# A change to a kernel

A Trainium2 kernel in raw Bass. Each change is traced through the code before it is run; then its result is given, and at the end why.

## The inputs

From the reference program:

~~~python
kernel_name = 'mk_conv_seq_d2_conv_nhwc128_r2_6e53fd'
~~~

The reference program's inputs, by name, type and shape:

~~~text
x: float32 [1, 256, 256, 64]
L0_conv_mask: float32 [1, 256, 256]
L0_conv_ln_w: float32 [64]
L0_conv_ln_b: float32 [64]
L0_conv_W_ap: float32 [64, 64]
L0_conv_b_ap: float32 [64]
L0_conv_W_ag: float32 [64, 64]
L0_conv_b_ag: float32 [64]
L0_conv_W_bp: float32 [64, 64]
L0_conv_b_bp: float32 [64]
L0_conv_W_bg: float32 [64, 64]
L0_conv_b_bg: float32 [64]
L0_conv_W_z: float32 [64, 64]
L0_conv_b_z: float32 [64]
L1_conv_ln1_w: float32 [64]
L1_conv_ln1_b: float32 [64]
L1_conv_left1: float32 [64, 64]
L1_conv_left2: float32 [64, 64]
L1_conv_right1: float32 [64, 64]
L1_conv_right2: float32 [64, 64]
L1_conv_ln2_w: float32 [64]
L1_conv_ln2_b: float32 [64]
L1_conv_out_w: float32 [64, 64]
L1_conv_gate: float32 [64, 64]
~~~

## The kernel

This version passes the check below. Parts that the changes do not touch are left out, as marked.

~~~python
from contextlib import ExitStack
import concourse.bass as bass
from concourse import mybir
F32 = mybir.dt.float32
BF16 = mybir.dt.bfloat16
ALU = mybir.AluOpType
ACT = mybir.ActivationFunctionType
P = 128
C = 64
N = 256
HALVES = N // P
EPS = 1e-5
ROOT_C = C ** 0.5
GUESS = float(0x5f375a86 - (1 << 30) - (1 << 22))
ROOT_FACTOR = 1.5 * ROOT_C
I32 = mybir.dt.int32
COLS = 8
STEPS = P // COLS
GRP = 16
GROUPS = P // GRP
CHUNKS = HALVES * GROUPS
CG = 8
GROUPS_C = C // CG
RING = 4
START = 4
def after(n):
    return START + 1 + n
QUADRANTS = [("z", 0, 0), ("z", 1, 0), ("z", 0, 1), ("z", 1, 1),
             ("x", 0, 0), ("x", 1, 0), ("x", 1, 1), ("x", 0, 1),
             ("p", 1, 1), ("p", 1, 0), ("p", 0, 0), ("p", 0, 1)]
X_BASE, P_BASE, LAST_BASE, M_END = 4 * STEPS, 8 * STEPS, 11 * STEPS, 12 * STEPS
def step(m):
    kind, rh, ch = QUADRANTS[m // STEPS]
    return kind, rh, ch, COLS * (m % STEPS)
def chunk_of(k):
    gens = [(0, "rhs", "col", 0), (0, "lhs", "row", 0), (0, "lhs", "row", 1), (0, "rhs", "col", 1)]
    if k < 4 * CHUNKS:
        layer, op, kind, half = gens[k // CHUNKS]
        i = k % CHUNKS
    elif k < 6 * CHUNKS:
        layer, op, kind, half = 1, ("lhs", "rhs")[k % 2], "row", 1
        i = (k - 4 * CHUNKS) // 2
    else:
        layer, op, kind, half = 1, ("rhs", "lhs")[k // CHUNKS - 6], "row", 0
        i = k % CHUNKS
    return layer, op, kind, half, i % GROUPS, i // GROUPS
DIRECT = CHUNKS
K_END = 8 * CHUNKS
LOAD_OF = {}
# ... lines 50 to 56 left out
FIRST_OF = {}
LAST_OF = {_k: _k for _k in range(DIRECT)}
# ... lines 59 to 61 left out
NEEDS = [2 * CHUNKS, 3 * CHUNKS, 4 * CHUNKS, 4 * CHUNKS, 6 * CHUNKS, 7 * CHUNKS, 8 * CHUNKS, 8 * CHUNKS]
RESTORED = {3: "lhs", 7: "rhs"}
UNITS = 2 * GROUPS_C
Z_LAGS = dict(load=-2, stats=0, centre=1, norm=2, high=2, low=3, turn_x=3, xt=4,
              col=4, store=5, project=4, gates=5, make=6)
X_LAGS = dict(turn=0, turn_out=0, mix=1, load=1, add=2, keep=3, stats=3, centre=5,
              norm=5, high=5, low=6, turn_x=7, xt=7, store=8, project=0, gates=0, make=1)
P_LAGS = dict(stats=-3, centre=-1, norm=0, turn=0, turn_out=1, mix=1, spread=-2,
              gate=0, gate_out=2, scale=2, load=2, residual=3, store=4, gate_load=-4, project=0, gates=1, make=1)
LATE_Z_LAGS = dict(Z_LAGS, turn_x=4, xt=5, col=5, store=6)
LAGS = {
    "z": Z_LAGS,
    "last z": LATE_Z_LAGS,
    "z in contraction": LATE_Z_LAGS,
    "second half": dict(LATE_Z_LAGS, project=0, gates=0, make=1, load=-4),
    "x with chunks": X_LAGS,
    "x alone": dict(X_LAGS, load=0, add=1, keep=2, stats=2, centre=4, norm=4, high=4,
                    low=5, turn_x=6, xt=6, store=7),
    "x every other tick": dict(X_LAGS, stats=4, centre=8, norm=8, high=8, low=9,
                               turn_x=10, xt=10, store=11),
    "p with chunks": P_LAGS,
    "p in contraction": dict(P_LAGS, gate_out=1, spread=-1, gate_load=-4),
    "p alone": dict(P_LAGS, gate_out=1, spread=-1, gate_load=-4),
}
def schedule():
    ticks = []
    def tick(phase, m=None, halves=(), unit=None, spill=None):
        ticks.append((phase, m, tuple(halves), unit, spill))
    def contraction(q, steps={}, spills={}):
        for u in range(UNITS):
            tick("z in contraction", steps.get(u), unit=(q, u), spill=spills.get(u))
# ... lines 93 to 101 left out
        tick("x with chunks", X_BASE + n, [64 + 2 * n, 65 + 2 * n])
    contraction(1)
    for n in range(STEPS):
        tick("x with chunks", X_BASE + STEPS + n, [96 + 2 * n, 97 + 2 * n])
    contraction(2)
    for n in range(STEPS):
        tick("x alone", X_BASE + 2 * STEPS + n)
    contraction(3)
    for n in range(2 * STEPS):
        tick("x every other tick", X_BASE + 3 * STEPS + n // 2 if n % 2 == 0 else None,
             [128 + 2 * n, 129 + 2 * n], spill=(1, 0, (n - 20) // 3) if n in (20, 23, 26, 29) else None)
    contraction(4, {}, {2 * n: (1, 1, n) for n in range(4)})
    for n in range(STEPS):
        tick("p with chunks", P_BASE + n, [192 + 2 * n, 193 + 2 * n])
# ... lines 116 to 128 left out
Z_LATE = 56
OTHERS_AT = 7
TICKS = schedule()
T_END = len(TICKS)
def due_stages():
    steps, halves, of_half = {}, {}, {}
    for t, (phase, m, hs, _, _) in enumerate(TICKS):
        for stage, lag in LAGS.get(phase, {}).items():
            if stage in ("project", "gates", "make"):
                for h in hs:
                    halves.setdefault((stage, t + lag), []).append(h)
                    of_half[(stage, h)] = t + lag
            elif m is not None:
                steps.setdefault((stage, t + lag), []).append(m)
                of_half[(stage, "step", m)] = t + lag
    return steps, halves, of_half
DUE_STEPS, DUE_HALVES, TICK_OF = due_stages()
def due(stage, t, kinds="zxp"):
    return [m for m in DUE_STEPS.get((stage, t), []) if step(m)[0] in kinds]
def due_halves(stage, t):
    return DUE_HALVES.get((stage, t), [])
def unit_at(t):
    return TICKS[t][3] if 0 <= t < T_END else None
MASK_FIRST, FIRST_MASKS = 22, 3 * C // 4
def first_masks_at(t):
    return range(max(0, t - MASK_FIRST), min(FIRST_MASKS, t - MASK_FIRST + 1))
VECTOR_MASKS = {0: ("lhs", 1, 2), 1: ("lhs", 0, 2), 2: ("rhs", 0, 2)}
EARLY = range(DIRECT + GROUPS, DIRECT + GROUPS + 6)
def ring_before(n):
    return n - 8 if n in (DIRECT + 14, DIRECT + 15) else n - 2
def ring_uses(n):
    return (n - DIRECT) // 2 + 1 - (3 if n >= DIRECT + 14 else 0)
def load_tick(n):
    layer, _, kind, half, group, other = chunk_of(FIRST_OF[n])
    last = 2 * STEPS + STEPS - 1 if n in EARLY else 0
    if kind == "row":
        last = STEPS * (QUADRANTS.index(("z" if layer == 0 else "x", half, other)) + 1) - 1
    else:
        last = X_BASE - 1
    stored = TICK_OF[("store", "step", last)]
    if n in EARLY:
        return stored + (n - EARLY[0]) // 2
    free = TICK_OF[("project", 2 * LAST_OF[ring_before(n)] + 1)]
    return max(stored, free)
LOADS_AT = {}
for _n in sorted(FIRST_OF):
    LOADS_AT.setdefault(load_tick(_n), []).append(_n)
def count_groups():
    groups, before = 0, {}
    for _, _, halves, unit, _ in TICKS:
        for h in halves:
            before[h] = groups
        if unit and unit[1] % 2:
            groups += 1
    return before
GROUPS_BEFORE = count_groups()
def first_after_contraction(h):
    return GROUPS_BEFORE[h] != GROUPS_BEFORE.get(h - 2, 0)
def centre_on_pool(m):
    return m < P_BASE
def triangle_layers(nc, x, mask, ln_w, ln_b, W_ap, b_ap, W_ag, b_ag, W_bp, b_bp, W_bg, b_bg,
# ... lines 190 to 192 left out
    xt_dram = [nc.dram_tensor(f"xt{n}", [HALVES, P, GROUPS, N, GRP], BF16).ap() for n in range(2)]
    xcol_dram = nc.dram_tensor("xcol", [HALVES, P, P, P], BF16).ap()
    x1_dram = nc.dram_tensor("x1", [N, N, C], F32).ap()
    spill_dram = [nc.dram_tensor(f"spill{n}", [P, HALVES, C, P], F32).ap() for n in range(2)]
    with ExitStack() as ctx:
        def sb(name, shape, dt=F32):
            return ctx.enter_context(nc.sbuf_tensor(name, shape, dt))
        def sem(name):
            return ctx.enter_context(nc.semaphore(name))
        operand = {"lhs": sb("lhs", [P, HALVES, C, P]), "rhs": sb("rhs", [P, HALVES, C, P])}
        quad = sb("quad", [P, P, C])
        last_quad = operand["lhs"][:, 0].rearrange("p c j -> p (c j)").rearrange(
            "p (g j c) -> p j g c", g=GROUPS_C, c=CG)
        chunk = sb("chunk", [P, 2, P * GRP], BF16)
        sig = sb("sig", [P, 2, C, COLS])
        masks = sb("masks", [P, 2, HALVES, N])
        mask_kj, mask_ki = masks[:, 0], masks[:, 1]
        xin = sb("xin", [P, RING, COLS, C])
        xc = sb("xc", [P, 2, COLS, C])
        split = sb("split", [P, 2, COLS, 2, C], BF16)
        gt = split[:, :, :, :, :].bitcast(F32).rearrange("p b t a c -> p b t (a c)")
        xt = sb("xt", [P, 2, GROUPS, GRP, GRP], BF16)
# ... lines 215 to 218 left out
        stats = sb("stats", [P, 4, COLS, 3])
        rstd = sb("rstd", [P, 2, 2, COLS])
        minus_var, guess, term = (sb(name, [P, 2, COLS]) for name in ("minus_var", "guess", "term"))
        ident = sb("ident", [P, P])
        ident_b = sb("ident_b", [P, P], BF16)
        ones_b = sb("ones_b", [P, P], BF16)
        w_lhs = [sb(f"w_lhs{n}", [P, 2, 2 * C], BF16) for n in range(2)]
        w_rhs = [sb(f"w_rhs{n}", [P, 2, 2 * C], BF16) for n in range(2)]
        w_gate = sb("w_gate", [P, 2, C], BF16)
        w_out = [sb(f"w_out{n}", [P, P]) for n in range(2)]
        bz_rows = sb("bz_rows", [P, C], BF16)
        ln2 = sb("ln2", [P, 2])
        banks = [ctx.enter_context(nc.psum_tensor(f"bank{n}", [P, 2, 512], F32)) for n in range(2)]
        ps_t = ctx.enter_context(nc.psum_tensor("ps_t", [P, COLS // 2, P], F32))
        ps_w = ctx.enter_context(nc.psum_tensor("ps_w", [P, COLS, C], F32))
        ps_x = ctx.enter_context(nc.psum_tensor("ps_x", [P, 2, COLS, P], BF16))
        ps_g = [ps_x[:, n].bitcast(F32).rearrange("p t c -> p (t c)").rearrange(
# ... lines 236 to 245 left out
        gchunk_landed = [sem(f"gchunk_landed{n}") for n in range(2)]
        gate_spread = sem("gate_spread")
        xt_stored = [sem(f"xt_stored{n}") for n in range(2)]
        col_done = sem("col_done")
        col_stored = [sem(f"col_stored{n}") for n in range(4)]
        spilled = [[sem(f"spilled{n}{kh}") for kh in range(HALVES)] for n in range(2)]
        restored = [sem(f"restored{n}") for n in range(2)]
        stats_done, newton, rooted = sem("stats_done"), sem("newton"), sem("rooted")
        centred_v, centred_p = sem("centred_v"), sem("centred_p")
        normed_v, normed_p, high_done, low_done = sem("normed_v"), sem("normed_p"), sem("high_done"), sem("low_done")
        x_turned, xt_done = sem("x_turned"), sem("xt_done")
        projected, gated, made = sem("projected"), sem("gated"), sem("made")
        masked_p, masked_v = sem("masked_p"), sem("masked_v")
        contracted, quad_done = sem("contracted"), sem("quad_done")
        turned, turned_out = sem("turned"), sem("turned_out")
# ... lines 261 to 263 left out
        def centred_by(m):
            return (centred_p, after(m)) if m < P_BASE else (centred_v, after(m - P_BASE))
        def normed_by(m):
            return (normed_v, after(m)) if m < X_BASE else (normed_p, after(m - X_BASE))
        def roots_of(pair):
            if OTHERS_AT + 5 <= 2 * pair < X_BASE:
                return ps_w[:, pair % 2, 0:2 * COLS].rearrange("p (s t) -> p s t", s=2)
            return rstd[:, pair % 2]
        def root_of(m):
            return roots_of(m // 2)[:, m % 2]
        scratch = quad[:, :, :].rearrange("p j c -> p (j c)")
        at = [0]
        def temp(rows, width):
            at[0] += width
            assert at[0] <= 6144
            return scratch[0:rows, at[0] - width:at[0]]
        staged = [scratch[:, 6144 + 512 * n:6144 + 512 * (n + 1)].bitcast(BF16) for n in range(4)]
        sig_staged = [sig[:, n].rearrange("p c t -> p (c t)").bitcast(BF16) for n in range(2)]
        SIG_STAGED = Z_LATE
        def col_buffer(m):
            if m < 2 * STEPS:
                return chunk[:, (m // 2) % 2, P * COLS * (m % 2):P * COLS * (m % 2 + 1)]
            if m < SIG_STAGED:
                return staged[m % 4]
            return sig_staged[m % 2]
# ... lines 289 to 306 left out
        PAIRED = X_BASE + 2 * STEPS + 1
        opair_2 = masks[:, 0].rearrange("p h n -> p (h n)").rearrange("p (n k) -> p n k", k=P)
        def opair_of(m):
            return opair_2 if PAIRED <= m < P_BASE and m % 2 else opair[:, :, :]
        def pairs_of_buffers(m):
            return 2 if PAIRED <= m < P_BASE else 1
        def gchunk_of(w):
            return gchunk if w < CHUNKS else chunk[:, w % 2]
        def column(v):
            return v.rearrange("(c a) -> c a", a=1)
        def row(v):
            return v.rearrange("(a c) -> a c", a=1)
        def set_loads(n):
            dst, wg, wv, bg, bv, layer = sets[n]
            todo = [(raw[n][:, 0:C], wg)]
            if wv is not None:
                todo.append((raw[n][:, C:2 * C], wv))
            if bg is not None:
                todo += [(bias_row[n][:, 0:C], row(bg)), (bias_row[n][:, C:2 * C], row(bv))]
            return todo
        def norm_loads(n):
            w, b = ((ln_w, ln_b), (ln1_w, ln1_b))[n]
            return [(norm_w[n], column(w)), (norm_b[n], column(b))]
        FIRST_SET, OTHER_SETS = 1, (0, 2, 3, 4)
# ... lines 331 to 333 left out
        act_loads = set_loads(2) + set_loads(3) + set_loads(4)
        for n, v in enumerate((ln2_w, ln2_b)):
            act_loads += [(ln2[h * C:(h + 1) * C, n:n + 1], column(v)) for h in range(2)]
        act_loads.append((bz, row(b_z).broadcast_to([P, C])))
        loads_diag = [(w_out[n][h * C:(h + 1) * C, h * C:(h + 1) * C], w)
                      for n, w in enumerate((W_z, out_w)) for h in range(2)]
        FIRST_LOADED = 16 * len(first_loads)
        LOADED = 16 * (len(loads) + len(act_loads) + len(loads_diag))
        def by_group(columns):
            return columns.rearrange("p (g j r) -> p j g r", g=GROUPS, r=GRP)
        def by_vector(columns):
            return columns.rearrange("p (j g r) -> p j g r", g=GROUPS, r=GRP)
        block = ctx.enter_context(nc.Block())
        @block.sync
        def _(sp):
            for s in x_stored:
                sp.sem_inc(s, 16)
            def load_x(m):
                kind, rh, ch, c0 = step(m)
                sp.wait_ge(*centred_by(m - RING))
                if m - RING >= X_BASE:
                    sp.wait_ge(x_stored[m % RING], 16 * ((m - RING - X_BASE) // RING + 2))
                if m == P_BASE:
                    for n in range(RING):
                        sp.wait_ge(x_stored[n], 16 * (4 * STEPS // RING + 1))
                src = x1_dram if kind == "p" else x3
                sp.dma_start(xin[:, m % RING], src[rh * P:(rh + 1) * P, ch * P + c0:ch * P + c0 + COLS, :]
                             ).then_inc(x_landed[m % RING], 16)
# ... lines 362 to 382 left out
            def load_gate(m):
                _, rh, ch, c0 = step(m)
                w = (m - P_BASE) // 2
                if w == 0:
                    for b in range(2):
                        sp.wait_ge(xt_stored[b], 16 * 32)
                if w == CHUNKS:
                    sp.wait_ge(projected, after(2 * K_END - 1))
                sp.wait_ge(gate_spread, after(w - 1 if w < CHUNKS else w - 2))
                sp.dma_start(gchunk_of(w).rearrange("p (g j r) -> p g j r", g=GROUPS, r=GRP),
                             xt_dram[1][rh, :, :, ch * P + c0:ch * P + c0 + GRP, :]
                             ).then_inc(gchunk_landed[w % 2], 16)
            def store_x(m):
                _, rh, ch, c0 = step(m)
                sp.wait_ge(added, after(m - X_BASE))
                sp.dma_start(x1_dram[rh * P:(rh + 1) * P, ch * P + c0:ch * P + c0 + COLS, :],
                             xin[:, m % RING]).then_inc(x_stored[m % RING], 16)
            def store_xt(m):
                kind, rh, ch, c0 = step(m)
                pair = m // 2
                sp.wait_ge(xt_done, after(m))
                sp.dma_start(xt_dram[kind == "x"][rh, :, :, ch * P + c0 - COLS:ch * P + c0 + COLS, :],
                             xt[:, pair % 2]).then_inc(xt_stored[pair % 2], 16)
            def store_cols(m):
                _, rh, _, c0 = step(m)
                sp.wait_ge(col_done, after(m))
                sp.dma_start(xcol_dram[rh, :, c0:c0 + COLS, :],
                             col_buffer(m).rearrange("p (j r) -> p j r", r=P)
                             ).then_inc(col_stored[m % 4], 16)
            def store_out(m):
                _, rh, ch, c0 = step(m)
                sp.wait_ge(summed, after(m - P_BASE))
                sp.dma_start(out3[rh * P:(rh + 1) * P, ch * P + c0:ch * P + c0 + COLS, :],
                             xin[:, m % RING]).then_inc(x_stored[m % RING], 16)
            def spill(layer, kh, part):
                if layer == 0:
                    if kh == 0:
                        sp.wait_ge(masked_p, 2 * C // 4 + C // 16 * (part + 1))
                    else:
                        sp.wait_ge(masked_v, UNITS // 4 * (part + 1))
                else:
                    sp.wait_ge(made, after(2 * (NEEDS[4] - (0 if kh else CHUNKS)) - 1))
                cs = slice(C // 4 * part, C // 4 * (part + 1))
                sp.dma_start(spill_dram[layer][:, kh, cs, :],
                             operand["lhs" if layer == 0 else "rhs"][:, kh, cs, :]
                             ).then_inc(spilled[layer][kh], 16)
            def restore(layer, group):
                q = 2 if layer == 0 else 6
                if group == 0:
                    for kh in range(HALVES):
                        sp.wait_ge(spilled[layer][kh], 16 * 4)
                sp.wait_ge(contracted, after(GROUPS_C * q + group))
                cs = slice(CG * group, CG * (group + 1))
                sp.dma_start(operand["lhs" if layer == 0 else "rhs"][:, :, cs, :],
                             spill_dram[layer][:, :, cs, :]).then_inc(restored[layer], 16)
            for m in range(RING):
                load_x(m)
            for dst, src in first_loads:
                sp.dma_start(dst, src).then_inc(first_loaded, 16)
            for dst, src in loads:
                sp.dma_start(dst, src).then_inc(loaded, 16)
            sp.wait_ge(zeroed, 1)
            for dst, src in loads_diag:
                sp.dma_start(dst, src).then_inc(loaded, 16)
            for t in range(T_END):
                for m in due("load", t):
# ... lines 449 to 471 left out
        @block.gpsimd
        def _(pool):
            g = nc.gpsimd
            for s in (centred_p, summed, normed_p):
                pool.sem_inc(s, START)
            g.memset(ident[:, :], 0.0).then_inc(idents, 1)
            for n in range(2):
                last = g.memset(w_out[n][:, :], 0.0)
            last.then_inc(zeroed, 1)
            g.memset(ones_b[:, :], 1.0).then_inc(idents, 1)
            pool.wait_ge(idents, 2)
            g.affine_select(out=ident[:, :], in_=ident[:, :], compare_op=ALU.not_equal, fill=1.0,
                            base=0, pattern=[[-1, P]], channel_multiplier=1).then_inc(idents, 1)
            def mask_operand(n):
                kh, c = n // (C // 4) % 2, 4 * (n % (C // 4))
                op, table = ("rhs", mask_kj) if n < 2 * C // 4 else ("lhs", mask_ki)
                if n == 0:
                    pool.wait_ge(ready, 2)
                if c == 0:
                    pool.wait_ge(made, after(CHUNKS * (n // (C // 4) + 1) - 1))
                part = operand[op][:, kh, c:c + 4, :]
                g.tensor_tensor(part, part, table[:, kh, 0:P].unsqueeze(1).broadcast_to([P, 4, P]),
                                ALU.mult).then_inc(masked_p, 1)
            def centre(m):
                h = m % 2
                pool.wait_ge(stats_done, after(m))
                pool.wait_ge(low_done, after(m - 2))
                g.tensor_tensor(xc[:, h, :, 1:], xin[:, m % RING, :, 1:],
                                stats[:, m % 4, :, 1:2].broadcast_to([P, COLS, C - 1]),
                                ALU.subtract).then_inc(centred_p, 1)
            def normalise(m):
                h, lo = m % 2, 0 if m >= P_BASE else 1
                pool.wait_ge(*centred_by(m))
                pool.wait_ge(rooted, after(m // 2))
                g.tensor_tensor(xc[:, h, :, lo:], xc[:, h, :, lo:],
                                root_of(m).unsqueeze(2).broadcast_to([P, COLS, C - lo]),
                                ALU.mult).then_inc(normed_p, 1)
            def add_residual(m):
                pool.wait_ge(scaled, after(m - P_BASE))
                pool.wait_ge(x_landed[m % RING], 16 * (m // RING + 1))
                g.tensor_tensor(xin[:, m % RING], xin[:, m % RING], gt[:, m % 2], ALU.add
                                ).then_inc(summed, 1)
            for t in range(T_END):
                for n in first_masks_at(t):
                    mask_operand(n)
                for m in due("centre", t, "zx"):
                    centre(m)
                for m in due("norm", t, "xp"):
                    normalise(m)
                for m in due("residual", t):
                    add_residual(m)
        @block.scalar
        def _(act):
            a = nc.scalar
            for s in (high_done, xt_done, col_done, gated, quad_done, turned_out, gate_sig,
                      gate_spread):
                act.sem_inc(s, START)
            for dst, src in act_loads:
                act.dma_start(dst, src).then_inc(loaded, 16)
            act.wait_ge(idents, 3)
            def gates(h):
                s = h % 2
                act.wait_ge(projected, after(h))
                act.wait_ge(made, after(h - 2))
                if h in (64, 65):
                    act.wait_ge(col_stored[s], 16 * STEPS // 2)
                    act.wait_ge(col_stored[s + 2], 16 * STEPS // 2)
                v = banks[s][:, :, :].rearrange("p b (t c) -> p c (b t)", c=2 * C)
                a.activation(sig[:, s], v[:, 0:C, :], ACT.Sigmoid).then_inc(gated, 1)
            def high(m):
                h = m % 2
                act.wait_ge(*normed_by(m))
                act.wait_ge(x_turned, after(m - 2))
                a.activation(split[:, h, :, 0, 1:], xc[:, h, :, 1:], ACT.Copy
                             ).then_inc(high_done, 1)
            def turn_out(m):
                o = m - X_BASE
                act.wait_ge(turned, after(o))
                act.wait_ge(mixed, after(o - pairs_of_buffers(m)))
                if m == PAIRED:
                    act.wait_ge(masked_v, 3 * UNITS)
                if m < P_BASE:
                    a.activation(opair_of(m), ps_t[:, :, :], ACT.Copy).then_inc(turned_out, 1)
                else:
                    a.activation(opair_of(m), ps_t[:, :, :], ACT.Identity, scale=ln2[:, 0:1],
                                 bias=ln2[:, 1:2]).then_inc(turned_out, 1)
            def xt_out(m):
                h, pair = m % 2, m // 2
                act.wait_ge(x_turned, after(m))
                if pair >= 2:
                    act.wait_ge(xt_stored[pair % 2], 16 * (pair // 2))
                a.activation(xt[:, pair % 2, :, COLS * h:COLS * (h + 1), :].rearrange("p g j r -> p j g r"),
                             ps_x[:, h].rearrange("p j (g r) -> p j g r", r=GRP), ACT.Copy
                             ).then_inc(xt_done, 1)
            def col_out(m):
# ... lines 567 to 574 left out
                else:
                    act.wait_ge(made, after(2 * NEEDS[0] - 1))
                    if m - 2 >= SIG_STAGED:
                        act.wait_ge(col_stored[(m - 2) % 4], 16 * ((m - 2 - 2 * STEPS) // 4 + 1))
                a.activation(col_buffer(m).rearrange("p (j r) -> p j r", r=P), ps_x[:, m % 2], ACT.Copy
                             ).then_inc(col_done, 1)
            def gate_out(m):
                n, h = m - P_BASE, m % 2
                act.wait_ge(gate_mm, after(n))
                act.wait_ge(summed, after(n - 2))
                if n < 2:
                    act.wait_ge(x_turned, after(P_BASE - 1))
                a.activation(gt[:, h], ps_g[h], ACT.Sigmoid).then_inc(gate_sig, 1)
            def spread_gate(m):
                w = (m - P_BASE) // 2
                act.wait_ge(gchunk_landed[w % 2], 16 * (w // 2 + 1))
                act.wait_ge(gate_mm, after(2 * w - 3))
                if w == 1:
                    act.wait_ge(mixed, after(4 * STEPS - 1))
                a.activation(by_vector(gspread[w % 2]), by_group(gchunk_of(w)), ACT.Copy).then_inc(gate_spread, 1)
            def fill_quadrant(e):
                q, n = e // GROUPS_C, e % GROUPS_C
                if e == 0:
                    for b in range(4):
                        act.wait_ge(col_stored[b], 16 * (SIG_STAGED - 2 * STEPS) // 4)
                if q in (5, 6) and n == 0:
                    act.wait_ge(*centred_by(P_BASE + (q - 4) * STEPS - 1))
                act.wait_ge(contracted, after(e))
                dst = last_quad[:, :, n] if q == 7 else quad[:, :, n * CG:(n + 1) * CG]
                a.activation(dst, banks[n % 2][:, :, :].rearrange("p b (c j) -> p j (b c)", j=P),
                             ACT.Copy).then_inc(quad_done, 1)
            for t in range(T_END):
                for m in due("xt", t):
                    xt_out(m)
                for m in due("gate_out", t):
                    gate_out(m)
                unit = unit_at(t - 1)
# ... lines 612 to 625 left out
        def _(dve):
# ... lines 627 to 630 left out
            def link(ins):
                chain[0] += 1
                ins.then_inc(prep_v, 1)
                dve.wait_ge(prep_v, chain[0])
# ... lines 635 to 639 left out
            def prepare_first():
                v.memset(fold, 0.0)
                link(v.memset(put_bias[0], 0.0))
                for h in range(2):
                    last = v.tensor_scalar(fold[:, h * C + 1:(h + 1) * C], ident[0:C, 1:C], ROOT_FACTOR, None,
                                           ALU.mult)
                link(last)
                for h in range(2):
                    v.memset(fold[0:1, h * C + 1:(h + 1) * C], -ROOT_FACTOR)
                dve.wait_ge(first_loaded, FIRST_LOADED)
                v.tensor_copy(put_bias[0][:, 0:1], norm_b[0])
                link(v.tensor_scalar(scaled_w[FIRST_SET], raw[FIRST_SET], norm_w[0], None, ALU.mult))
            def keep_first():
                w = sets[FIRST_SET][0]
                dve.wait_ge(prep_pe, 1)
                link(v.tensor_copy(w[:, 0, :], prep_ps[FIRST_SET]))
                v.tensor_tensor(w[:, 1, :], prep_ps[FIRST_SET], w[:, 0, :], ALU.subtract).then_inc(ready, 1)
            def prepare_others():
                v.memset(put_bias[1], 0.0)
                link(v.memset(bz_rows[:, :], 0.0))
                dve.wait_ge(loaded, LOADED)
                v.tensor_copy(put_bias[1][:, 0:1], norm_b[1])
                for n in OTHER_SETS:
                    last = v.tensor_scalar(scaled_w[n], raw[n], norm_w[sets[n][5]], None, ALU.mult)
                link(last)
            def prepare_bias():
                link(v.tensor_copy(bz_part[0], bz))
                link(v.tensor_tensor(bz_rest[0], bz, bz_part[0], ALU.subtract))
                link(v.tensor_copy(bz_part[1], bz_rest[0]))
                link(v.tensor_tensor(bz_rest[1], bz_rest[0], bz_part[1], ALU.subtract))
                link(v.tensor_copy(bz_part[2], bz_rest[1]))
                for n in range(3):
                    v.tensor_copy(bz_rows[32 * n:32 * n + 1, :], bz_part[n][32 * n:32 * n + 1, :])
# ... lines 673 to 685 left out
            def make(h):
# ... lines 687 to 693 left out
                    dve.wait_ge(spilled[0][1], 16 * 4)
                if h // 2 == 6 * CHUNKS:
                    dve.wait_ge(spilled[1][0], 16 * 4)
                if h // 2 == 6 * CHUNKS + GROUPS:
                    dve.wait_ge(spilled[1][1], 16 * 4)
                dve.wait_ge(gated, after(h))
                dst = operand[op][:, other, :, GRP * group + COLS * s:GRP * group + COLS * (s + 1)]
                ps = banks[s][:, :, :].rearrange("p b (t c) -> p c (b t)", c=2 * C)
                v.tensor_tensor(dst, ps[:, C:2 * C, :], sig[:, s], ALU.mult).then_inc(made, 1)
            def mask_unit(q, u):
                op, low_kh, high_kh = VECTOR_MASKS[q]
                table, half = (mask_ki, P * (q == 1)) if op == "lhs" else (mask_kj, P)
                dve.wait_ge(made, after(2 * NEEDS[q] - 1))
                part = operand[op][:, low_kh:high_kh, CG // 2 * u:CG // 2 * (u + 1), :]
                v.tensor_tensor(part, part, table[:, low_kh:high_kh, half:half + P].unsqueeze(2).broadcast_to(
                    [P, high_kh - low_kh, CG // 2, P]), ALU.mult).then_inc(masked_v, 1)
            def statistics(m):
                kind, _, _, c0 = step(m)
# ... lines 712 to 715 left out
                if kind == "x":
                    dve.wait_ge(added, after(m - X_BASE))
                if kind == "p":
                    dve.wait_ge(quad_done, after(GROUPS_C * (5 + (m - P_BASE) // STEPS) - 1))
                for c in range(0, COLS, 2):
                    if m >= LAST_BASE:
                        src = last_quad[:, c0 + c:c0 + c + 2].rearrange("p a g c -> p g c a")
                    elif kind == "p":
                        src = quad[:, c0 + c:c0 + c + 2, :].rearrange("p a c -> p c a")
                    else:
                        src = xin[:, m % RING, c:c + 2, :].rearrange("p a c -> p c a")
                    last = v.bn_stats(stats[:, m % 4, c:c + 2, :].rearrange("p a s -> p (a s)"), src)
                    if c == COLS - 2:
                        last.then_inc(stats_done, 1)
                    root_in_gap()
            unfinished = []
            def root(pair, n):
                before = 8 * pair
                if n == 0:
                    dve.wait_ge(rooted, after(pair - 1))
                    dve.wait_ge(stats_done, after(2 * pair + 1))
                    v.tensor_scalar(minus_var[:, :, :], stats[:, 2 * (pair % 2):2 * (pair % 2) + 2, :, 2],
                                    C * EPS, -0.5, ALU.add, ALU.mult).then_inc(newton, 1)
                if n == 1:
                    dve.wait_ge(newton, before + 1)
                    v.tensor_scalar(guess[:, :, :].bitcast(I32), minus_var[:, :, :].bitcast(I32),
                                    -0.5, GUESS, ALU.mult, ALU.add).then_inc(newton, 1)
                if n in (2, 6):
                    dve.wait_ge(newton, before + n)
# ... lines 745 to 765 left out
            def root_in_gap():
                if unfinished:
                    pair, n = unfinished.pop()
                    root(pair, n)
                    if n < 8:
                        unfinished.append((pair, n + 1))
            def add(m):
                dve.wait_ge(mixed, after(m - X_BASE))
                dve.wait_ge(x_landed[m % RING], 16 * (m // RING + 1))
                v.tensor_tensor(xin[:, m % RING], xin[:, m % RING], ps_w[:, :, :], ALU.add
                                ).then_inc(added, 1)
            def normalise(m):
                h = m % 2
                dve.wait_ge(*centred_by(m))
                dve.wait_ge(rooted, after(m // 2))
                v.tensor_tensor(xc[:, h, :, 1:], xc[:, h, :, 1:],
                                root_of(m).unsqueeze(2).broadcast_to([P, COLS, C - 1]),
                                ALU.mult).then_inc(normed_v, 1)
            def centre(m):
                h, c0 = m % 2, step(m)[3]
                if m - 2 >= P_BASE:
                    dve.wait_ge(turned, after(m - X_BASE - 2))
                else:
                    dve.wait_ge(low_done, after(m - 2))
                dve.wait_ge(stats_done, after(m))
                mean = stats[:, m % 4, :, 1:2]
                if m >= LAST_BASE:
                    v.tensor_tensor(xc[:, h].rearrange("p t (g c) -> p t g c", c=CG), last_quad[:, c0:c0 + COLS],
                                    mean.unsqueeze(3).broadcast_to([P, COLS, GROUPS_C, CG]),
                                    ALU.subtract).then_inc(centred_v, 1)
                else:
                    v.tensor_tensor(xc[:, h], quad[:, c0:c0 + COLS, :], mean.broadcast_to([P, COLS, C]),
                                    ALU.subtract).then_inc(centred_v, 1)
            def low(m):
                h = m % 2
                dve.wait_ge(high_done, after(m))
                v.tensor_tensor(split[:, h, :, 1, 1:], xc[:, h, :, 1:], split[:, h, :, 0, 1:],
                                ALU.subtract).then_inc(low_done, 1)
            def scale(m):
                n, h = m - P_BASE, m % 2
                dve.wait_ge(gate_sig, after(n))
                dve.wait_ge(mixed, after(m - X_BASE))
                v.tensor_tensor(gt[:, h], ps_w[:, :, :], gt[:, h], ALU.mult).then_inc(scaled, 1)
            for t in range(T_END):
                halves = due_halves("make", t)
# ... lines 811 to 862 left out
        def _(pe):
# ... lines 864 to 867 left out
            def prepare(n):
                w = C if sets[n][2] is None else 2 * C
                dst = prep_ps[n][:, 0:w]
                mm(dst, fold, scaled_w[n], start=True, stop=False)
                last = mm(dst, put_bias[sets[n][5]], raw[n], start=False, stop=sets[n][3] is None)
                if sets[n][3] is not None:
                    last = mm(dst, ident[0:1, :], bias_row[n], start=False, stop=True)
                return last
            def prepare_first():
                pe.wait_ge(prep_v, 3)
                pe.wait_ge(first_loaded, FIRST_LOADED)
                prepare(FIRST_SET).then_inc(prep_pe, 1)
            def prepare_others():
                pe.wait_ge(prep_v, 6)
                pe.wait_ge(loaded, LOADED)
                for n in OTHER_SETS:
                    prepare(n)
                for kh in range(HALVES):
                    for ih in range(HALVES):
                        last = nc.tensor.transpose(ps_t[:, 2 * kh + ih, :],
                                                   mask_kj[:, ih, kh * P:(kh + 1) * P], ident[:, :])
                last.then_inc(prep_pe, 1)
            def project(h):
# ... lines 891 to 908 left out
                if first_after_contraction(h):
                    pe.wait_ge(quad_done, after(GROUPS_BEFORE[h] - 2 + s))
                w = (w_lhs if op == "lhs" else w_rhs)[layer]
                ps = banks[s][:, :, :].rearrange("p b (t c) -> p (b t) c", c=2 * C)
# ... lines 913 to 921 left out
            def contract(q, u):
# ... lines 923 to 925 left out
                if q == 0:
                    pe.wait_ge(masked_p, FIRST_MASKS - UNITS + u + 1)
                if q in VECTOR_MASKS:
                    pe.wait_ge(masked_v, UNITS * q + u + 1)
                if part == 0:
                    if q in RESTORED:
                        pe.wait_ge(restored[0 if q < 4 else 1], 16 * (u // 2 + 1))
                    pe.wait_ge(quad_done, after(e - 2))
                bank = banks[(u // 2) % 2][:, :, :].rearrange("p b (c j) -> p (b c) j", j=P)
                for n in range(CG // 2 * part, CG // 2 * (part + 1)):
                    c = u // 2 * CG + n
                    for kh in range(HALVES):
                        last = mm(bank[:, n], operand["lhs"][:, kh, c, :], operand["rhs"][:, kh, c, :],
                                  start=kh == 0, stop=kh == HALVES - 1)
                if part == 1:
                    last.then_inc(contracted, 1)
            def turn(m):
                o, c0 = m - X_BASE, step(m)[3]
                pe.wait_ge(turned_out, after(o - 1))
                if m < P_BASE:
                    pe.wait_ge(quad_done, after(GROUPS_C * (o // STEPS + 1) - 1))
                    src = quad[:, c0:c0 + COLS, :].rearrange("p (a b) c -> p a (b c)", b=2)
                else:
                    pe.wait_ge(*normed_by(m))
                    src = xc[:, m % 2].rearrange("p (a b) c -> p a (b c)", b=2)
                for n in range(COLS // 2):
                    last = nc.tensor.transpose(ps_t[:, n, :], src[:, n, :], ident[:, :])
                last.then_inc(turned, 1)
            def mix(m):
                o = m - X_BASE
                pe.wait_ge(turned_out, after(o))
                pe.wait_ge(added, after(min(o - 1, 4 * STEPS - 1)))
                if m < P_BASE:
                    layer = 0
                    if o == 0:
                        pe.wait_ge(*normed_by(X_BASE - 1))
                    mm(ps_w[:, :, :], ones_b[:, :],
                       bz_rows[:, :].unsqueeze(1).broadcast_to([P, COLS, C]), start=True, stop=True)
                else:
                    layer = 1
                    pe.wait_ge(scaled, after(m - P_BASE - 1))
                for n in range(COLS // 2):
                    last = mm(ps_w[:, 2 * n:2 * n + 2, :], opair_of(m)[:, n, :], w_out[layer][:, :],
                              start=layer == 1, stop=True,
                              skip_group_check=layer == 0)
                last.then_inc(mixed, 1)
            def turn_x(m):
                h = m % 2
                pe.wait_ge(low_done, after(m))
                pe.wait_ge(xt_done, after(m - 2))
                pe.wait_ge(col_done, after(min(m - 2, X_BASE - 1)))
                for n in range(COLS):
                    last = nc.tensor.transpose(ps_x[:, h, n, :],
                                               split[:, h, n].rearrange("p a c -> p (a c)"),
                                               ident_b[:, :])
                last.then_inc(x_turned, 1)
            def gate_product(m):
                n, h = m - P_BASE, m % 2
                if n < 2:
                    pe.wait_ge(xt_done, after(P_BASE - 1))
                pe.wait_ge(gate_spread, after(n // 2))
                pe.wait_ge(gate_sig, after(n - 2))
                for c in range(COLS):
                    x_vec = gspread[(n // 2) % 2].rearrange("p (j r) -> p j r", r=P)[:, COLS * h + c, :]
                    mm(ps_g[h][:, c, :], x_vec, w_gate[:, 0, :], start=True, stop=False)
                    last = mm(ps_g[h][:, c, :], x_vec, w_gate[:, 1, :], start=False, stop=True)
                last.then_inc(gate_mm, 1)
# ... lines 993 to 1011 left out
_INS = ['x', 'L0_conv_mask', 'L0_conv_ln_w', 'L0_conv_ln_b', 'L0_conv_W_ap', 'L0_conv_b_ap',
# ... lines 1013 to 1016 left out
_OUTS = [((1, 256, 256, 64), 'float32')]
def kernel(**inputs):
# ... lines 1019 to 1024 left out
    for name in _INS:
        a = _np.ascontiguousarray(inputs[name])
        arrays[f"in_{name}_dram"] = a
        args.append(nc.dram_tensor(f"in_{name}_dram", a.shape, _mybir.dt.from_np(a.dtype), kind="ExternalInput").ap())
    for i, (shape, dtype) in enumerate(_OUTS):
        dt = _mybir.dt.from_np(_np.dtype(dtype))
        args.append(nc.dram_tensor(f"out_{i}_dram", shape, dt, kind="ExternalOutput").ap())
# ... lines 1032 to 1036 left out
~~~

## The check

Each version is built for the chip and then run in the instruction-level simulator with its race detector on. The run must end, and the outputs must be finite and agree with the reference within bounds. A version can fail by a data race, a semaphore race, a deadlock, NaN or inf, wrong values, a read of memory that it has not written, or a refusal by the build. The simulator fills memory that was never written with NaN and refuses most reads of bytes that still belong to an earlier tile.

## Change 1, to the kernel above

~~~diff
--- before.py
+++ after.py
@@ -75,8 +75,7 @@
     "z in contraction": LATE_Z_LAGS,
     "second half": dict(LATE_Z_LAGS, project=0, gates=0, make=1, load=-4),
     "x with chunks": X_LAGS,
-    "x alone": dict(X_LAGS, load=0, add=1, keep=2, stats=2, centre=4, norm=4, high=4,
-                    low=5, turn_x=6, xt=6, store=7),
+    "x in contraction": X_LAGS,
     "x every other tick": dict(X_LAGS, stats=4, centre=8, norm=8, high=8, low=9,
                                turn_x=10, xt=10, store=11),
     "p with chunks": P_LAGS,
@@ -105,8 +104,7 @@
         tick("x with chunks", X_BASE + STEPS + n, [96 + 2 * n, 97 + 2 * n])
     contraction(2)
     for n in range(STEPS):
-        tick("x alone", X_BASE + 2 * STEPS + n)
-    contraction(3)
+        tick("x in contraction", X_BASE + 2 * STEPS + n, unit=(3, n))
     for n in range(2 * STEPS):
         tick("x every other tick", X_BASE + 3 * STEPS + n // 2 if n % 2 == 0 else None,
              [128 + 2 * n, 129 + 2 * n], spill=(1, 0, (n - 20) // 3) if n in (20, 23, 26, 29) else None)
@@ -201,8 +199,18 @@
             return ctx.enter_context(nc.semaphore(name))
         operand = {"lhs": sb("lhs", [P, HALVES, C, P]), "rhs": sb("rhs", [P, HALVES, C, P])}
         quad = sb("quad", [P, P, C])
-        last_quad = operand["lhs"][:, 0].rearrange("p c j -> p (c j)").rearrange(
-            "p (g j c) -> p j g c", g=GROUPS_C, c=CG)
+        lhs_0 = operand["lhs"][:, 0].rearrange("p c j -> p (c j)")
+        quad_0 = quad[:, :, :].rearrange("p j c -> p (j c)")
+        def quadrant(q):
+            if q == 3:
+                return lhs_0.rearrange("p (c b n) -> p c b n", c=C, b=2)
+            if q == 7:
+                return quad_0.rearrange("p (g j c) -> p j g c", g=GROUPS_C, c=CG)
+            return (quad_0 if q < 4 else lhs_0).rearrange("p (j c) -> p j c", c=C)
+        def operand_of(layer, op, kh):
+            if layer == 1 and op == "lhs" and kh == 0:
+                return quad_0.rearrange("p (c j) -> p c j", j=P)
+            return operand[op][:, kh]
         chunk = sb("chunk", [P, 2, P * GRP], BF16)
         sig = sb("sig", [P, 2, C, COLS])
         masks = sb("masks", [P, 2, HALVES, N])
@@ -226,6 +234,7 @@
         w_rhs = [sb(f"w_rhs{n}", [P, 2, 2 * C], BF16) for n in range(2)]
         w_gate = sb("w_gate", [P, 2, C], BF16)
         w_out = [sb(f"w_out{n}", [P, P]) for n in range(2)]
+        w_pairs = sb("w_pairs", [P, P])
         bz_rows = sb("bz_rows", [P, C], BF16)
         ln2 = sb("ln2", [P, 2])
         banks = [ctx.enter_context(nc.psum_tensor(f"bank{n}", [P, 2, 512], F32)) for n in range(2)]
@@ -337,6 +346,7 @@
         act_loads.append((bz, row(b_z).broadcast_to([P, C])))
         loads_diag = [(w_out[n][h * C:(h + 1) * C, h * C:(h + 1) * C], w)
                       for n, w in enumerate((W_z, out_w)) for h in range(2)]
+        loads_diag += [(w_pairs[h:P:2, h * C:(h + 1) * C], W_z) for h in range(2)]
         FIRST_LOADED = 16 * len(first_loads)
         LOADED = 16 * (len(loads) + len(act_loads) + len(loads_diag))
         def by_group(columns):
@@ -475,8 +485,8 @@
             for s in (centred_p, summed, normed_p):
                 pool.sem_inc(s, START)
             g.memset(ident[:, :], 0.0).then_inc(idents, 1)
-            for n in range(2):
-                last = g.memset(w_out[n][:, :], 0.0)
+            for w in (*w_out, w_pairs):
+                last = g.memset(w[:, :], 0.0)
             last.then_inc(zeroed, 1)
             g.memset(ones_b[:, :], 1.0).then_inc(idents, 1)
             pool.wait_ge(idents, 2)
@@ -516,10 +526,10 @@
                     mask_operand(n)
                 for m in due("centre", t, "zx"):
                     centre(m)
+                for m in due("residual", t):
+                    add_residual(m)
                 for m in due("norm", t, "xp"):
                     normalise(m)
-                for m in due("residual", t):
-                    add_residual(m)
         @block.scalar
         def _(act):
             a = nc.scalar
@@ -597,12 +607,19 @@
                 if e == 0:
                     for b in range(4):
                         act.wait_ge(col_stored[b], 16 * (SIG_STAGED - 2 * STEPS) // 4)
+                if q == 4 and n == 0:
+                    act.wait_ge(turned, after(4 * STEPS - 1))
                 if q in (5, 6) and n == 0:
                     act.wait_ge(*centred_by(P_BASE + (q - 4) * STEPS - 1))
                 act.wait_ge(contracted, after(e))
-                dst = last_quad[:, :, n] if q == 7 else quad[:, :, n * CG:(n + 1) * CG]
-                a.activation(dst, banks[n % 2][:, :, :].rearrange("p b (c j) -> p j (b c)", j=P),
-                             ACT.Copy).then_inc(quad_done, 1)
+                src = banks[n % 2][:, :, :].rearrange("p b (c j) -> p (b c) j", j=P)
+                if q == 3:
+                    dst = quadrant(3)[:, n * CG:(n + 1) * CG]
+                    src = src.rearrange("p c (n b) -> p c b n", b=2)
+                else:
+                    dst = quadrant(7)[:, :, n] if q == 7 else quadrant(q)[:, :, n * CG:(n + 1) * CG]
+                    src = src.rearrange("p c j -> p j c")
+                a.activation(dst, src, ACT.Copy).then_inc(quad_done, 1)
             for t in range(T_END):
                 for m in due("xt", t):
                     xt_out(m)
@@ -697,7 +714,9 @@
                 if h // 2 == 6 * CHUNKS + GROUPS:
                     dve.wait_ge(spilled[1][1], 16 * 4)
                 dve.wait_ge(gated, after(h))
-                dst = operand[op][:, other, :, GRP * group + COLS * s:GRP * group + COLS * (s + 1)]
+                if h // 2 == 4 * CHUNKS:
+                    dve.wait_ge(turned, after(3 * STEPS - 1))
+                dst = operand_of(layer, op, other)[:, :, GRP * group + COLS * s:GRP * group + COLS * (s + 1)]
                 ps = banks[s][:, :, :].rearrange("p b (t c) -> p c (b t)", c=2 * C)
                 v.tensor_tensor(dst, ps[:, C:2 * C, :], sig[:, s], ALU.mult).then_inc(made, 1)
             def mask_unit(q, u):
@@ -719,9 +738,9 @@
                     dve.wait_ge(quad_done, after(GROUPS_C * (5 + (m - P_BASE) // STEPS) - 1))
                 for c in range(0, COLS, 2):
                     if m >= LAST_BASE:
-                        src = last_quad[:, c0 + c:c0 + c + 2].rearrange("p a g c -> p g c a")
+                        src = quadrant(7)[:, c0 + c:c0 + c + 2].rearrange("p a g c -> p g c a")
                     elif kind == "p":
-                        src = quad[:, c0 + c:c0 + c + 2, :].rearrange("p a c -> p c a")
+                        src = quadrant(4)[:, c0 + c:c0 + c + 2].rearrange("p a c -> p c a")
                     else:
                         src = xin[:, m % RING, c:c + 2, :].rearrange("p a c -> p c a")
                     last = v.bn_stats(stats[:, m % 4, c:c + 2, :].rearrange("p a s -> p (a s)"), src)
@@ -790,11 +809,11 @@
                 dve.wait_ge(stats_done, after(m))
                 mean = stats[:, m % 4, :, 1:2]
                 if m >= LAST_BASE:
-                    v.tensor_tensor(xc[:, h].rearrange("p t (g c) -> p t g c", c=CG), last_quad[:, c0:c0 + COLS],
+                    v.tensor_tensor(xc[:, h].rearrange("p t (g c) -> p t g c", c=CG), quadrant(7)[:, c0:c0 + COLS],
                                     mean.unsqueeze(3).broadcast_to([P, COLS, GROUPS_C, CG]),
                                     ALU.subtract).then_inc(centred_v, 1)
                 else:
-                    v.tensor_tensor(xc[:, h], quad[:, c0:c0 + COLS, :], mean.broadcast_to([P, COLS, C]),
+                    v.tensor_tensor(xc[:, h], quadrant(4)[:, c0:c0 + COLS], mean.broadcast_to([P, COLS, C]),
                                     ALU.subtract).then_inc(centred_v, 1)
             def low(m):
                 h = m % 2
@@ -935,7 +954,7 @@
                 for n in range(CG // 2 * part, CG // 2 * (part + 1)):
                     c = u // 2 * CG + n
                     for kh in range(HALVES):
-                        last = mm(bank[:, n], operand["lhs"][:, kh, c, :], operand["rhs"][:, kh, c, :],
+                        last = mm(bank[:, n], operand_of(q // 4, "lhs", kh)[:, c, :], operand["rhs"][:, kh, c, :],
                                   start=kh == 0, stop=kh == HALVES - 1)
                 if part == 1:
                     last.then_inc(contracted, 1)
@@ -944,28 +963,31 @@
                 pe.wait_ge(turned_out, after(o - 1))
                 if m < P_BASE:
                     pe.wait_ge(quad_done, after(GROUPS_C * (o // STEPS + 1) - 1))
-                    src = quad[:, c0:c0 + COLS, :].rearrange("p (a b) c -> p a (b c)", b=2)
+                    if o < 3 * STEPS:
+                        src = quadrant(0)[:, c0:c0 + COLS].rearrange("p (a b) c -> p a (b c)", b=2)
+                    else:
+                        src = quadrant(3)[:, :, :, c0 // 2:c0 // 2 + COLS // 2].rearrange("p c b n -> p n (c b)")
                 else:
                     pe.wait_ge(*normed_by(m))
                     src = xc[:, m % 2].rearrange("p (a b) c -> p a (b c)", b=2)
                 for n in range(COLS // 2):
-                    last = nc.tensor.transpose(ps_t[:, n, :], src[:, n, :], ident[:, :])
+                    last = nc.tensor.transpose(ps_t[:, n, :], src[:, n], ident[:, :])
                 last.then_inc(turned, 1)
             def mix(m):
                 o = m - X_BASE
                 pe.wait_ge(turned_out, after(o))
                 pe.wait_ge(added, after(min(o - 1, 4 * STEPS - 1)))
                 if m < P_BASE:
-                    layer = 0
+                    layer, w = 0, w_out[0] if o < 3 * STEPS else w_pairs
                     if o == 0:
                         pe.wait_ge(*normed_by(X_BASE - 1))
                     mm(ps_w[:, :, :], ones_b[:, :],
                        bz_rows[:, :].unsqueeze(1).broadcast_to([P, COLS, C]), start=True, stop=True)
                 else:
-                    layer = 1
+                    layer, w = 1, w_out[1]
                     pe.wait_ge(scaled, after(m - P_BASE - 1))
                 for n in range(COLS // 2):
-                    last = mm(ps_w[:, 2 * n:2 * n + 2, :], opair_of(m)[:, n, :], w_out[layer][:, :],
+                    last = mm(ps_w[:, 2 * n:2 * n + 2, :], opair_of(m)[:, n, :], w[:, :],
                               start=layer == 1, stop=True,
                               skip_group_check=layer == 0)
                 last.then_inc(mixed, 1)
~~~

### Trace

1. The diff, in order.
   - LAGS: "x alone" goes and "x in contraction" = X_LAGS arrives.
   - schedule(): 16 x ticks now carry unit (3, n), and `contraction(3)` is removed.
   - Views: `last_quad` is replaced by `lhs_0`, `quad_0`, `quadrant(q)` and `operand_of`.
   - New SBUF tensor `w_pairs`, with two DMAs into it and a third Pool memset before `zeroed`.
   - Pool: residual is issued before norm.
   - fill_quadrant: a wait on `turned` at q == 4, and a new destination per q.
   - make: a wait on `turned` at k = 64, and a destination from `operand_of`.
   - statistics, centre and contract read the new views.
   - turn and mix: `quadrant(3)` and `w_pairs` serve o = 48..63.

2. Tick counts. STEPS = 128/8 = 16 and UNITS = 2*8 = 16, so units (3,0)..(3,15) are all issued. `count_groups` still adds one per odd unit: 32 groups precede h = 128. `first_after_contraction(128)` holds, and project(128) and project(129) wait for `quad_done` of e = 30 and 31. This agrees with the old count.

3. Does contraction 3 overwrite data that turn still reads? Turns o = 32..47 read `quadrant(0)`, which is `quad` holding q = 2. They wait for `quad_done, after(8*3-1)`, which is e = 23. Fill e = 23 falls one tick after unit (2,15), in the first new tick, as it did under "x alone". Fills of q = 3 now go to `lhs_0`, so `quad` stays whole.

4. Does the q = 3 fill destroy the lhs operand that contraction 3 needs? `quadrant(3)[:, n*CG:(n+1)*CG]` covers floats 1024n..1024n+1023 of `lhs_0`. Contract reads channel c at 128c..128c+127, and group n has channels 8n..8n+7: the same bytes. The fill waits for `contracted, after(e)`, incremented by the group's last matmul, and the Trainium skill's tensor engine page says matmuls complete in program order. For n = 0, 3 and 7 only spent channels are overwritten. The restore DMA of the same channels was awaited through `restored` before the matmuls. This closes.

5. Is the pair layout right? The source is [c, j] with j = 2n+b, stored as [c][b][n]. turn takes "p c b n -> p n (c b)": c steps 128 and b steps 64, so the pair merges into one step of 64 with count 128. For c0 = 0 and 120 the n slice is 0..3 and 60..63. The transpose leaves partition 2c+b. `w_pairs[h:P:2, h*C:(h+1)*C]` puts W_z[c] at row 2c+h, column block h. The product in `ps_w[:, 2n:2n+2]` is therefore j = c0+2n+b for b = 0, 1, as `add` expects.

6. Who fills `w_pairs`? Pool clears it, and the increment of `zeroed` rides on the last of three memsets. Each Pool core works its instructions in order, so that completion covers the earlier two. SP waits `zeroed` before `loads_diag`, and LOADED counts the list's length, now including the two new entries. PE waits for LOADED in prepare_others before any mix. The DMA destination steps two partitions in dim 0; the skill's DMA page takes partitions from dim 0, and the one-row step rule is for compute engines. Its 64 rows by 64 columns match W_z.

7. Space. `w_pairs` adds 512 bytes. Printed tensors sum to 210504 bytes with it. Lines 215 to 218 are left out; an `opair` of 2048 bytes would give 212552 against about 208 KiB. The total cannot be completed, so nothing printed shows an overflow.

8. Does layer 1's make hit live bytes? k = 64 is lhs, other 0, so the destination is `quad`. make at h = 128 and 129 waits `turned, after(47)`, the last turn of q = 2. lhs other 1 and rhs are last read by contraction 3, which project(128) follows on PE. `lhs_0` takes no layer 1 make, so turns o = 48..63 keep q = 3; they wait for e = 31. At k = 112 lhs again goes to `quad`, after contraction 5's matmuls on PE. No collision is left.

9. Second-layer fills. q = 4 writes `lhs_0` after `turned, after(63)`, the last read of q = 3. q = 5 and 6 keep the `centred_by` waits, for P_BASE+15 and P_BASE+31. q = 7 writes `quadrant(7)[:, :, n]`, floats 1024n..1024n+1023 of `quad`, again the lhs channels just consumed. q = 6 in `lhs_0` stays readable meanwhile. statistics and centre follow the same views, with `LAST_BASE` switching to `quad`.

10. Could the denser phase deadlock? A step per tick with X_LAGS is the "x with chunks" rhythm. load(m) at t+1 needs centre(m-4) at t+1 and the store of m-4, at t-1; neither needs load(m). contract waits for `quad_done, after(e-2)`, filled in an earlier tick. With T the last merged tick, its stats, centre and turn_x fall at T+3, T+5 and T+7. The next x step's fall at T+5, T+9 and T+11, in order. Chunk loads for half 1, other 1 need store(111) at T+8; k = 80 is projected at T+17. load_chunk is partly left out.

11. `opair_2` over mask_kj: turn_out(PAIRED) waits `masked_v, 3 * UNITS` = 48, all vector masks, finished by contraction 2. Two buffers with `mixed, after(o-2)` protect reuse. Contraction uses `banks`, while turn and mix use `ps_t` and `ps_w`, so no bank is shared.

12. Pool swap: residual(m-3) needs scaled(m-3), from the previous tick, whose mix and turn rest on norm(m-3), issued three ticks earlier. Moving it before norm(m) forms no cycle.

13. Fill shapes: for q = 3 both sides are [P,8,2,64]; otherwise [P,128,8]. ACT reads PSUM and writes SBUF, which is legal. Transposes keep [P,128] inputs, with step 64 in SBUF for q = 3.

14. Weighing: no fault was found. The riskiest new access is the in-place fill of `lhs_0` during contraction 3, closed by `act.wait_ge(contracted, after(e))`; next is make into `quad`, closed by the wait for `turned, after(3 * STEPS - 1)`. Residual risk lies in the left-out tick loops and the SBUF margin. The forecast is a pass.

Verdict before the run: it passes the check (chance of passing: 82 in 100).

### Result

The version failed with a semaphore race.

~~~text
SemaphoreRace: PE (I-14490) waits for semaphore $138 restored0 >= 32, which can be met by SP (I-761) (incremented it to 32) and also by SP (I-761) (incremented it to 32), SP (I-765) (incremented it to 48), SP (I-785) (incremented it to 128): on hardware the wait may pass after either.
~~~

## Trying a fix

PE's wait for 32 on `restored0` is `16 * (u // 2 + 1)` at q = 3, u = 2. I-761 raises the count to 32; I-765 (48) and I-785 (128) belong to later groups. A DMA spreads over several engines, unordered between them, so a later group's shares can fill the count while group 1 is still landing. `restore` waits only for `contracted` of contraction 2, never for this wait. Before, sixteen "x alone" ticks followed; their loads likely showed PE that every restore had landed. Replacing `contraction(3)` by `unit=(3, n)` removed that gap. The wait must leave no increment uncounted: all eight groups, 128. One semaphore per group would need more semaphores. Contraction 7 uses the same line, but its timing is unchanged and passed.

~~~diff
--- before.py
+++ after.py
@@ -949,5 +949,5 @@
                 if part == 0:
                     if q in RESTORED:
-                        pe.wait_ge(restored[0 if q < 4 else 1], 16 * (u // 2 + 1))
+                        pe.wait_ge(restored[0 if q < 4 else 1], 16 * (GROUPS_C if q == 3 else u // 2 + 1))
                     pe.wait_ge(quad_done, after(e - 2))
                 bank = banks[(u // 2) % 2][:, :, :].rearrange("p b (c j) -> p (b c) j", j=P)
~~~

With 128 awaited, all eight increments are counted and none remains to race. Every restore needs only contraction 2, which precedes this wait on PE, so a deadlock would need SP to issue the last restore behind work that needs contraction 3; the left-out SP loop likely does not. No space or semaphore is added. The main risk is a second fault in the merged ticks, such as project(128) waiting for a fill behind `xt_out`. Chance of passing: 66 in 100.

The patched version passed the check.

The pass confirms that waiting for all eight restores closes this race. The run ended, so SP does not hold the last restore behind work that needs contraction 3, although the SP loop itself is left out. The patch was not run on a chip. It over-orders: contraction 3's first group waits for the last restore, although it needs only its own channels. "Only `contracted`" misses `spilled` at group 0. "Must leave no increment uncounted" is too strong: increments ordered after the wait, or after the increments that it counts, are safe. The loads' role is a guess. Contraction 7 keeps its running count; its ticks are left out, so what orders its restores cannot be read here.

## Why change 1 failed

The deciding rule is the Trainium skill's DMA page: a DMA's engines finish independently, so with several DMAs in flight on one semaphore, a wait that counts 16 for each of the earlier ones only does not show that they have landed. An increment left uncounted is safe if ordered after the wait, or after the increments that the wait counted.

Before the change sixteen ticks stood between contractions 2 and 3, and the same line passed; the printed lines do not settle what ordered the restores there. On a chip the matmuls could read lhs channels not yet restored.

The trace in hindsight. Step 4 went wrong. It closed the restore with "The restore DMA of the same channels was awaited through `restored` before the matmuls." It assumed that a running count on a shared semaphore means that the earlier restores have landed. The printed `restore` has no wait between its DMAs for one to land.

Step 2 checked the `quad_done` count but did not ask which waits had relied on the removed "x alone" ticks. Restore 7 is released by e = 23, the last group of contraction 2, while unit (3, 0) now stands in the very next tick. That adjacency was visible in the diff. Step 14 then named the in-place fill as the riskiest access, resting on the same unproved arrival.

To carry over. When a change moves a consumer closer to a run of DMAs that share one semaphore, check at each wait whether a later DMA that the wait does not count can be in flight. If one can, and it is not ordered after the landing of the counted ones, a cumulative multiple of 16 does not show that the earlier transfers have landed.
